# A change to a kernel

A Trainium2 kernel in raw Bass. Each change is traced through the code before it is run; then its result is given, and at the end why.

## The inputs

From the reference program:

~~~python
kernel_name = 'mk_flamingo_gated_d1_seqx_r4_b667d5'
~~~

The reference program's inputs, by name, type and shape:

~~~text
x: float32 [4, 512, 256]
ctx_1024: float32 [4, 1601, 256]
itok_BxS_0_511: int32 [4, 512]
g_xattn: float32 [1]
g_ffn: float32 [1]
L0_xattn_Wq: float32 [256, 256]
L0_xattn_Wkv: float32 [512, 256]
L0_xattn_Wo: float32 [256, 256]
L0_ffn_gate_w: float32 [8, 256]
L0_ffn_w1: float32 [8, 256, 1024]
L0_ffn_b1: float32 [8, 1024]
L0_ffn_w2: float32 [8, 1024, 256]
L0_ffn_b2: float32 [8, 256]
~~~

## The kernel

This version passes the check below. Parts that the changes do not touch are left out, as marked.

~~~python
from contextlib import ExitStack
import concourse.bass as bass
from concourse import mybir
P = 128
F32 = mybir.dt.float32
F16 = mybir.dt.float16
BF16 = mybir.dt.bfloat16
I32 = mybir.dt.int32
U8 = mybir.dt.uint8
U32 = mybir.dt.uint32
ALU = mybir.AluOpType
ACT = mybir.ActivationFunctionType
AX_X = mybir.AxisListType.X
HEADS, WIN, TOP_K = 16, 4, 2
EPS = 1e-5
MASKED = -3.0e38
X_SCALE, W_SCALE, H_SCALE = 64.0, 64.0, 4.0
def flamingo_layer(nc, x, ctx_in, seg, g_xattn, g_ffn, Wq, Wkv, Wo, gate_w, w1, b1, w2, b2, out):
    B, S, D = x.shape
    CTX = ctx_in.shape[1]
    E, _, F = w1.shape
    T = B * S // P
    TPB = S // P
    HD = D // HEADS
    KC = D // P
    FC = F // P
    NT = T * TOP_K + E - 1
    N_TOK = B * S
    CHUNKS = CTX // P
    UNITS = 4 * E
    UC = KC * F // 2
    assert TPB == 4 and KC == 2 and FC == 8 and T == 16 and UNITS == 2 * T and D == 256
    xd = nc.dram_tensor("tokens_split", (N_TOK + P, 2 * D), F16).ap()
    acc = nc.dram_tensor("rows_sum", (N_TOK + P, D), F32).ap()
    kvd = nc.dram_tensor("keys_values", (B * CTX, 2 * D), F32).ap()
# ... lines 36 to 45 left out
    with ExitStack() as ctx:
        def sb(name, shape, dt):
            return ctx.enter_context(nc.sbuf_tensor(name, shape, dt))
        def sem(name):
            return ctx.enter_context(nc.semaphore(name))
        w_parts = sb("w_parts", [P, UNITS + 2, 2, UC], F16)
        xs = sb("xs", [P, T, D], F32)
# ... lines 53 to 55 left out
        kv3 = sb("kv3", [P, 3, B, 2 * D], BF16)
# ... lines 57 to 66 left out
        xnT = sb("xnT", [P, KC, P], F32)
        aT = sb("aT", [P, KC, P], F32)
        x2 = sb("x2", [P, D], F32)
        x2T = sb("x2T", [P, KC, P], F32)
        xsplit = sb("xsplit", [P, 2, 2 * D], F16)
        ident = sb("ident", [P, P], F32)
        ident16 = sb("ident16", [P, P], F16)
        before = sb("before", [P, P], F16)
# ... lines 75 to 92 left out
        st1 = sb("st1", [P, T, 6], F32)
        mv1 = sb("mv1", [P, T, 2], F32)
        rstd1 = sb("rstd1", [P, T], F32)
        st2 = sb("st2", [P, 6], F32)
        mv2 = sb("mv2", [P, 2, 2], F32)
        var2 = sb("var2", [P, 1], F32)
        rstd2 = sb("rstd2", [P, 2, 1], F32)
        score = sb("score", [P, 2, WIN, HEADS], F32)
# ... lines 101 to 103 left out
        rden = sb("rden", [P, HEADS], F32)
        logit = sb("logit", [P, T, E], F32)
        sel0 = sel[:, 0, :, :].rearrange("p j c -> p (j c)")
        sel1 = sel[:, 1, :, :].rearrange("p j c -> p (j c)")
        wq_raw = sel0[:, 0:512].rearrange("p (o c) -> p o c", o=2)
        wkv_raw = sel0[:, 512:1536].rearrange("p (o c) -> p o c", o=4)
        wo_raw = sel0[:, 1536:2048].rearrange("p (o c) -> p o c", o=2)
        ctx0 = sel1[:, 0:1024].rearrange("p (b d) -> p b d", b=B)
        WkvT = sel1[:, 1024:2048].rearrange("p (k c) -> p k c", k=KC)
        ctx_g = sel1[:, 0:256]
        ctxT_g = sel1[:, 256:512].rearrange("p (k c) -> p k c", k=KC)
        kv_g = sel1[:, 512:1024]
        last_places = w_parts[:, UNITS:UNITS + 2, :, :].rearrange("p u a c -> p (u a c)")
        seg_i = last_places.bitcast(I32)
        kv_rest = xsplit[:, :, :].rearrange("p a c -> p (a c)").bitcast(F32)
        ctxT = [x2T, aT]
        row_hot = sel[:, :, :, :].rearrange("p a j c -> p (a j c)").rearrange("p (n r) -> p n r", r=P)
        kv_words = kv3[:, :, :, :].rearrange("p a b c -> p (a b c)").bitcast(F32)
        col_val = kv_words[:, 0:2 * T * 2 * NT].rearrange("p (n a q) -> p n a q", a=2, q=NT)
        flat_x2T = x2T[:, :, :].rearrange("p k c -> p (k c)")
        flat_aT = aT[:, :, :].rearrange("p k c -> p (k c)")
        spare = seg16[:, :].bitcast(F32)
        def over(i, *dims, spare=spare):
            names = " ".join("abc"[:len(dims)])
            n = 1
            for d in dims:
                n *= d
            return spare[:, i:i + n].rearrange(f"p ({names}) -> p {names}", **dict(zip("abc", dims)))
        r_mx = sb("r_mx", [P, T], F32)
        r_ex = over(0, T, E, spare=x2[:, :])
        r_sum = sb("r_sum", [P, T], F32)
        r_rs = sb("r_rs", [P, T], F32)
        r_p = over(128, T, E, spare=x2[:, :])
        r_m8 = over(0, T, 8)
        r_i8 = over(128, T, 8).bitcast(U32)
        r_i2 = sb("r_i2", [P, T, 2], F32)
        r_oh = over(256, 2, T, E)
        r_m16 = over(192, T, E // 2, spare=flat_x2T).rearrange("p t e -> p (t e)").bitcast(F16).rearrange("p (t e) -> p t e", t=T)
        r_tot = over(512, E, T)
        r_go = sb("r_go", [P, E, T], F32)
        r_inc = over(640, E, T)
        r_exc = over(768, E, T)
        r_ni = sb("r_ni", [P, E], I32)
        r_ti = sb("r_ti", [P, E], I32)
# ... lines 148 to 150 left out
        r_start = sb("r_start", [P, E], F32)
        r_base = over(896, T, E)
        r_tmp = over(0, T, E, spare=xn[:, :])
        r_slot = over(0, 2, T, spare=flat_aT)
        r_si = over(32, 2, T, spare=flat_aT).bitcast(I32)
        r_qi = over(64, 2, T, spare=flat_aT).bitcast(I32)
        r_ri = over(96, 2, T, spare=flat_aT).bitcast(I32)
        r_q = over(128, 2, T, spare=flat_aT)
        r_r = over(160, 2, T, spare=flat_aT)
        r_w = sb("r_w", [P, 2, T], F32)
        r_comb = over(128, T, E, spare=xn[:, :])
        r_combT = last_places[0:E, :].bitcast(F32).rearrange("e (t p) -> e t p", p=P)
        pad_row = sb("pad_row", [P, 1], F32)
        l_empty = flat_x2T[:, 0 * NT:1 * NT]
        l_idx = flat_x2T[:, 1 * NT:2 * NT]
        slot_row = sb("slot_row", [P, NT], I32)
        slot_w = sb("slot_w", [P, NT], F32)
        l_cmp = over(0, NT, E, spare=kv_rest)
        l_e = flat_x2T[:, 2 * NT:3 * NT]
        tile_e = sb("tile_e", [P, NT], I32)
        gcol = sb("gcol", [P, 2, 1], I32)
        scol = sb("scol", [P, 2, 1], I32)
        sel0_16 = sel0.bitcast(F16)
        xg = [sel0_16[:, 512 * i:512 * i + 512] for i in range(2)]
        xT = [sel0_16[:, 1024 + 512 * i:1536 + 512 * i].rearrange("p (a c) -> p a c", a=4) for i in range(2)]
        y_sb = [sel0[:, 1024 + 256 * i:1280 + 256 * i] for i in range(2)]
        h32 = [sel1[:, 1024 * i:1024 * i + 1024] for i in range(2)]
        kv16 = kv_words.bitcast(F16)
        h_hi = [kv16[:, 1024 * i:1024 * i + 1024] for i in range(2)]
        h_lo = [kv16[:, 2048 + 1024 * i:3072 + 1024 * i] for i in range(2)]
        ps = ctx.enter_context(nc.psum_tensor("ps", [P, 8, 512], F32))
        ps_t = ps[:, 0, :]
        ps_q = ps[:, 1, :]
        ps_sel = ps[:, 2:6, :]
        ps_a = ps[:, 6, :]
        ps_o = ps[:, 7, :]
        ps_x16 = ps[:, 0, :].bitcast(F16)
        ps_h = [ps[:, 1:3, :].rearrange("p a c -> p (a c)"), ps[:, 3:5, :].rearrange("p a c -> p (a c)")]
        ps_y = [ps[:, 5, :], ps[:, 6, :]]
        names = """unused x_in0 x_in1 x_in2 x_in3 seg_in wraw_in small_in ctx_in w_in0 w_in1 w_in2 w_in3 consts cast_consts
            seg_cast seg_f segt_ps setup seg_flag gates_t ps_wT ps_small wT small_T ctxT_ps ctxT_sb
            kv_ps kv_hi kv_r kv_mid kv_done
            g_ctx g_ctxT_ps g_ctxT g_kv_ps g_kv g_stored g_col g_rows
            stats1 aggr1 var1 rstd1_ok xn_ok xnT_ps xnT_ok q_ps hot_ok sel_ps sel_ok
            kprod scored masked topped shifted exped summed inverted prob_ok v_ok aT_ps aT_ok o_ps
            x1_ok stats2 aggr2 var2_ok rstd2_ok x2_ok x2hi_ok xsplit_ok xd_out0 xd_out1 x2T_ps x2T_ok logit_ps logit_ok
            w_scaled w_hi_ok0 w_hi_ok1 w_lo_ok0 w_lo_ok1 zero_out
            rt rt_exp rt_ps list_ps combT_ps combT_ok b2_ps acc_ok acc_out
# ... lines 199 to 201 left out
        def wait(eng, name, value):
            if not isinstance(value, int) or value > 0:
                eng.wait_ge(s[name], value)
        def wait_apart(eng, name, value):
            wait(eng, name, value)
            if not isinstance(value, int):
                eng.sem_inc(s["unused"], 1)
        def half_count(t, parity):
            return 8 * (t - parity) + 16
        def attention_steps(eng, step, lead, lag):
            def fixed(t):
                step(t, t % 4, lambda d: 0 <= t + d < T)
            for t in range(-lead, 4):
                fixed(t)
            with eng.Fori(1, 3) as b:
                for k in range(4):
                    step(b * 4 + k, k, lambda d: True)
            for t in range(12, T + lag):
                fixed(t)
        def expert_steps(eng, step, lead, lag):
            def fixed(q):
                step(q, q % 2, lambda d: 0 <= q + d < NT)
            for q in range(-lead, 4):
                fixed(q)
            with eng.Fori(2, (NT - 4) // 2) as i:
                for k in range(2):
                    step(i * 2 + k, k, lambda d: True)
            for q in range((NT - 4) // 2 * 2, NT + lag):
                fixed(q)
        def at(v):
            return slice(v, v + 1) if isinstance(v, int) else bass.ds(v, 1)
        def tile_of(ap, v):
            return ap[:, at(v), :].rearrange("p o c -> p (o c)")
        def spread_mid(ap, n):
            return ap.rearrange("p (o c) -> p o c", o=1).to_broadcast([P, n, ap.shape[1]])
        def raw(u):
            return w_parts[:, at(u + 2), :, :].rearrange("p o a c -> p (o a c)").bitcast(F32)
        def part_of(u, a):
            return w_parts[:, at(u), a, :].rearrange("p o c -> p (o c)")
        def flag(eng):
            eng.wait_ge(s["seg_flag"], 1)
            return eng.value_load(general_i[0:1, 0:1], min_val=0, max_val=1)
        @block.sync
        def _(sp):
# ... lines 246 to 249 left out
            sp.dma_start(wo_raw, Wo.rearrange("(o p) c -> p o c", p=P)).then_inc(s["wraw_in"], 16)
            sp.dma_start(ctx0, ctx_first).then_inc(s["ctx_in"], 16)
            sp.wait_ge(s["consts"], 6)
            sp.dma_start(xd[N_TOK:N_TOK + P, :], zeros[:, :]).then_inc(s["zero_out"], 16)
            sp.dma_start(acc[N_TOK:N_TOK + P, :], zeros[:, :].bitcast(F32)).then_inc(s["zero_out"], 16)
            def chunk(n, row):
                sp.dma_start(ctx_g, ctx_rows[bass.ds(row, P), :]).then_inc(s["g_ctx"], 16)
                sp.wait_ge(s["g_kv"], n + 1)
                sp.dma_start(kvd[bass.ds(row, P), :], kv_g).then_inc(s["g_stored"], 16)
                wait_apart(sp, "g_stored", n * 16 + 16)
            def weights_in(t, k):
                e = t // 2 if isinstance(t, int) else (t - k) // 2 + k // 2
                if k % 2 == 0:
                    src = w1_v[at(e), :, :, :].rearrange("o p k f -> p (o k) f")
                    shape = dict(k=KC)
                else:
                    src = w2_v[at(e), :, :, :].rearrange("o p c n -> p (o c) n")
                    shape = dict(k=FC)
                places = slice(2 * t + 2, 2 * t + 4) if isinstance(t, int) else bass.ds(t * 2 + 2, 2)
                dst = w_parts[:, places, :, :].rearrange("p u a c -> p (u a c)").bitcast(F32)\
                    .rearrange("p (k n) -> p k n", **shape)
                sp.dma_start(dst, src).then_inc(s[f"w_in{k}"], 16)
# ... lines 272 to 274 left out
            with sp.If(general > 0):
                sp.wait_ge(s["kv_done"], B)
                with sp.Fori(0, B) as b:
                    with sp.Fori(0, CHUNKS) as c:
                        chunk(b * (CHUNKS + 1) + c, b * CTX + c * P)
                    chunk(b * (CHUNKS + 1) + CHUNKS, b * CTX + (CTX - P))
            sp.wait_ge(s["seg_cast"], 1)
            def step(t, k, live):
                if live(4):
                    wait_apart(sp, f"w_in{k}", (t - k) * 4 + 16)
                    weights_in(t + 4, k)
                if live(-2):
                    wait_apart(sp, "xsplit_ok", t - 1)
                    sp.dma_start(xd_v[at(t - 2), :, :].rearrange("o p d -> p (o d)"),
                                 xsplit[:, k % 2, :]).then_inc(s[f"xd_out{k % 2}"], 16)
            attention_steps(sp, step, 0, 2)
            for b in range(B):
                sp.wait_ge(s["acc_ok"], TPB * (b + 1))
                sp.dma_start(acc_v[:, TPB * b:TPB * b + TPB, :],
                             xs[:, TPB * b:TPB * b + TPB, :]).then_inc(s["acc_out"], 16)
            sp.wait_ge(s["scattered"], 16 * NT)
            sp.dma_start(out_rows, acc[0:N_TOK, :]).then_inc(s["out_done"], 16)
            sp.wait_ge(s["out_done"], 16)
# ... lines 298 to 301 left out
        def _(pool):
            pool.memset(ident[:, :], 0.0).then_inc(s["consts"], 1)
            pool.memset(before[:, :], 1.0).then_inc(s["consts"], 1)
            pool.memset(ones16[:, :], 1.0).then_inc(s["consts"], 1)
# ... lines 306 to 318 left out
            for b in range(B):
                pool.dma_start(xs[:, TPB * b:TPB * b + TPB, :], x_v[:, TPB * b:TPB * b + TPB, :])\
                    .then_inc(s[f"x_in{b}"], 16)
            pool.wait_ge(s["aggr1"], T)
            pool.tensor_scalar(rstd1[:, :], mv1[:, :, 1], EPS, None, ALU.add).then_inc(s["var1"], 1)
            pool.wait_ge(s["var1"], 1)
            pool.tensor_tensor(rstd1[:, :], rstd1[:, :], half[:, :], ALU.pow).then_inc(s["rstd1_ok"], 1)
            general = flag(pool)
            def step(t, k, live):
                if live(1):
                    with pool.If(general > 0):
                        pool.wait_ge(s["g_stored"], 16 * B * (CHUNKS + 1))
                        pool.wait_ge(s["setup"], 1)
                        wait(pool, "aT_ps", t)
                        for j in range(WIN):
                            pool.tensor_copy(win_col[:, j, :], win_i[:, at(t + 1), j]).then_inc(s["g_col"], 1)
                        wait_apart(pool, "g_col", t * WIN + 2 * WIN)
                        for j in range(WIN):
                            pool.indirect_dma_start(sel[:, (k + 1) % 2, j, :], None, kvd,
                                                    bass.IndirectOffsetOnAxis(win_col[:, j, :], 0))\
                                .then_inc(s["g_rows"], 16)
                        pool.wait_ge(s["g_rows"], t * 16 * WIN + 32 * WIN)
                        for j in range(WIN):
                            pool.sem_inc(s["sel_ok"], 1)
                if live(0):
                    pool.wait_ge(s["w_scaled"], t + 1)
                    pool.tensor_tensor(part_of(t * 2 + 1, 1), raw(t * 2 + 1), part_of(t * 2 + 1, 0), ALU.subtract)\
                        .then_inc(s["w_lo_ok1"], 1)
                    pool.wait_ge(s["prob_ok"], t + 1)
                    v = sel[:, k % 2, :, D:2 * D].rearrange("p j (h d) -> p j h d", d=HD)
                    pr = prob[:, k % 2, :, :].rearrange("p j (h o) -> p j h o", o=1).to_broadcast([P, WIN, HEADS, HD])
                    pool.tensor_tensor(v, v, pr, ALU.mult).then_inc(s["v_ok"], 1)
                if live(-1):
                    n = (k + 1) % 2
                    wait_apart(pool, "aggr2", t)
                    pool.tensor_scalar(var2[:, :], mv2[:, n, 1:2], EPS, None, ALU.add).then_inc(s["var2_ok"], 1)
                    pool.wait_ge(s["var2_ok"], t)
                    pool.tensor_tensor(rstd2[:, n, :], var2[:, :], half[:, 0:1], ALU.pow)\
                        .then_inc(s["rstd2_ok"], 1)
            attention_steps(pool, step, 1, 1)
            for n in range(2):
                pool.wait_ge(s[f"xd_out{n}"], 16 * T // 2)
            pool.wait_ge(s["zero_out"], 32)
            pool.wait_ge(s["rt"], RT_LIST)
            def moe(q, k, live):
                if live(3):
                    n = (k + 1) % 2
                    wait(pool, f"gathered{n}", half_count(q + 1, n))
                    pool.tensor_copy(gcol[:, n, :], slot_row[:, at(q + 3)]).then_inc(s["gcol_ok"], 1)
                    wait(pool, "gcol_ok", q + 4)
                    wait_apart(pool, "xT_ps", q + 2)
                    pool.indirect_dma_start(xg[n], None, xd, bass.IndirectOffsetOnAxis(gcol[:, n, :], 0))\
                        .then_inc(s[f"gathered{n}"], 16)
                if live(-1):
# ... lines 373 to 378 left out
                    wait_apart(pool, "y_ok", q)
                    pool.indirect_dma_start(acc, bass.IndirectOffsetOnAxis(scol[:, n, :], 0), y_sb[n], None,
                                            compute_op=ALU.add).then_inc(s["scattered"], 16)
            expert_steps(pool, moe, 3, 1)
            pool.wait_ge(s["scattered"], 16 * NT)
        @block.scalar
        def _(act):
# ... lines 386 to 394 left out
            act.wait_ge(s["ps_wT"], 1)
            act.activation(WqT[:, :, :].rearrange("p k c -> p (k c)"), ps_sel[:, 0, :], ACT.Copy).then_inc(s["wT"], 1)
            act.activation(WkvT[:, 0, :], ps_sel[:, 1, :], ACT.Copy).then_inc(s["wT"], 1)
            act.activation(WkvT[:, 1, :], ps_sel[:, 2, :], ACT.Copy).then_inc(s["wT"], 1)
            act.activation(WoT[:, :, :].rearrange("p k c -> p (k c)"), ps_sel[:, 3, :], ACT.Copy).then_inc(s["wT"], 1)
            act.wait_ge(s["ps_small"], 1)
            act.activation(gateT[:, :, :].rearrange("p k c -> p (k c)"), ps_a[:, 0:KC * E], ACT.Copy)\
                .then_inc(s["small_T"], 1)
            act.activation(b1T[:, :], ps_a[:, 64:64 + E * FC], ACT.Copy).then_inc(s["small_T"], 1)
            for b in range(B):
                act.wait_ge(s["ctxT_ps"], b + 1)
                act.activation(ctxT[b % 2][:, :, :].rearrange("p k c -> p (k c)"),
                               ps[:, b % 2, 0:256], ACT.Copy).then_inc(s["ctxT_sb"], 1)
                act.wait_ge(s["kv_ps"], b + 1)
                act.activation(kv3[:, 0, b, :], ps_o, ACT.Copy).then_inc(s["kv_hi"], 1)
                act.wait_ge(s["kv_r"], b + 1)
                act.activation(kv3[:, 1, b, :], kv_rest, ACT.Copy).then_inc(s["kv_mid"], 1)
            general = flag(act)
            def chunk(n):
                act.wait_ge(s["g_ctxT_ps"], n + 1)
                act.activation(ctxT_g.rearrange("p k c -> p (k c)"), ps_t[:, 0:256], ACT.Copy).then_inc(s["g_ctxT"], 1)
                act.wait_ge(s["g_kv_ps"], n + 1)
                act.activation(kv_g, ps_sel[:, 0, :], ACT.Copy).then_inc(s["g_kv"], 1)
            with act.If(general > 0):
                with act.Fori(0, B * (CHUNKS + 1)) as n:
                    chunk(n)
            def step(t, k, live):
                if live(0):
                    act.wait_ge(s[f"w_in{k}"], (t - k) * 4 + 16)
                    wait_apart(act, "w_lo_ok1", t)
                    act.activation(part_of(t * 2 + 1, 0), raw(t * 2 + 1), ACT.Copy, scale=W_SCALE)\
                        .then_inc(s["w_hi_ok1"], 1)
                    wait_apart(act, "w_hi_ok1", t + 1)
                    act.activation(raw(t * 2 + 1), raw(t * 2 + 1), ACT.Copy, scale=W_SCALE)\
                        .then_inc(s["w_scaled"], 1)
                if live(1):
                    act.wait_ge(s["xnT_ps"], t + 2)
                    wait(act, "q_ps", t + 1)
                    act.activation(xnT[:, :, :].rearrange("p k c -> p (k c)"), ps_t[:, 0:256], ACT.Copy)\
                        .then_inc(s["xnT_ok"], 1)
                if live(-1):
                    act.wait_ge(s["aT_ps"], t)
                    wait(act, "o_ps", t - 1)
                    act.activation(aT[:, :, :].rearrange("p k c -> p (k c)"), ps_a[:, 0:256], ACT.Copy)\
                        .then_inc(s["aT_ok"], 1)
                if live(0):
                    act.wait_ge(s["shifted"], t + 1)
                    act.activation(prob[:, k % 2, :, :].rearrange("p j h -> p (j h)"),
                                   score[:, k % 2, :, :].rearrange("p j h -> p (j h)"), ACT.Exp,
                                   scale=float(HD) ** -0.5).then_inc(s["exped"], 1)
                if live(1):
                    with act.If(general < 1):
                        wait(act, "aT_ps", t)
                        for j in range(WIN):
                            act.wait_ge(s["sel_ps"], t * WIN + (WIN + j + 1))
                            act.activation(sel[:, (k + 1) % 2, j, :], ps_sel[:, j, :], ACT.Copy)\
                                .then_inc(s["sel_ok"], 1)
                if live(0):
                    act.wait_ge(s[f"w_in{k}"], (t - k) * 4 + 16)
                    wait_apart(act, "w_lo_ok0", t)
                    act.activation(part_of(t * 2, 0), raw(t * 2), ACT.Copy, scale=W_SCALE).then_inc(s["w_hi_ok0"], 1)
                if live(-2):
                    act.wait_ge(s["x2T_ps"], t - 1)
                    wait(act, "logit_ps", t - 2)
                    act.activation(x2T[:, :, :].rearrange("p k c -> p (k c)"), ps_t[:, 256:512], ACT.Copy)\
                        .then_inc(s["x2T_ok"], 1)
                    act.wait_ge(s["logit_ps"], t - 1)
                    act.activation(tile_of(logit, t - 2), ps_a[:, 256:256 + E], ACT.Copy).then_inc(s["logit_ok"], 1)
            attention_steps(act, step, 1, 2)
            act.wait_ge(s["rt"], RT_SHIFT)
            act.activation(r_ex[:, :, :], r_tmp[:, :, :], ACT.Exp).then_inc(s["rt_exp"], 1)
            for g in range(4):
                act.wait_ge(s["combT_ps"], g + 1)
                act.activation(r_combT[:, 4 * g:4 * g + 4, :].rearrange("e t p -> e (t p)"), ps_sel[0:E, g, :],
                               ACT.Copy).then_inc(s["combT_ok"], 1)
            def moe(q, k, live):
                if live(0):
                    e = act.value_load(tile_e[0:1, at(q)], min_val=0, max_val=E - 1)
                    biases = b1T[:, bass.ds(e * FC, FC)]
                    wait(act, "hlo_ok", q * 2 - 2)
                    for c in range(FC):
                        if c % 4 == 0:
                            act.wait_ge(s["h_ps"], q * 2 + (c // 4 + 1))
                        act.activation(h32[k][:, c * P:c * P + P], ps_h[k][:, c * P:c * P + P], ACT.Silu,
                                       bias=biases[:, c:c + 1], scale=1.0 / (X_SCALE * W_SCALE))\
                            .then_inc(s["silu_ok"], 1)
            act.wait_ge(s["rt"], RT_LIST)
            expert_steps(act, moe, 0, 0)
        @block.tensor
        def _(pe):
            pe.wait_ge(s["consts"], 8)
            pe.wait_ge(s["wraw_in"], 48)
            for o in range(2):
                for c in range(KC):
                    pe.transpose(ps_sel[:, 0, c * D + o * P:c * D + o * P + P], wq_raw[:, o, c * P:c * P + P], ident[:, :])
                    pe.transpose(ps_sel[:, 3, c * D + o * P:c * D + o * P + P], wo_raw[:, o, c * P:c * P + P], ident[:, :])
            for o in range(4):
                for c in range(KC):
                    mm = pe.transpose(ps_sel[:, 1 + c, o * P:o * P + P], wkv_raw[:, o, c * P:c * P + P], ident[:, :])
            mm.then_inc(s["ps_wT"], 1)
            pe.wait_ge(s["small_in"], 80)
            for c in range(KC):
                pe.transpose(ps_a[:, c * E:c * E + E], gate_raw[:, c * P:c * P + P], ident[0:E, 0:E])
            pe.transpose(ps_a[:, 64:64 + E * FC], b1_raw[:, :], ident[0:E * FC, 0:E * FC]).then_inc(s["ps_small"], 1)
            pe.wait_ge(s["seg_f"], 1)
            pe.wait_ge(s["wT"], 4)
            pe.transpose(ps_sel[:, 3, 0:T], segr[:, :], ident[0:T, 0:T]).then_inc(s["segt_ps"], 1)
            pe.wait_ge(s["ctx_in"], 16)
            for b in range(B):
                wait(pe, "ctxT_sb", b - 1)
                for c in range(KC):
                    mm = pe.transpose(ps[:, b % 2, P * c:P * c + P],
                                      ctx0[:, b, c * P:c * P + P], ident[:, :])
                mm.then_inc(s["ctxT_ps"], 1)
                pe.wait_ge(s["ctxT_sb"], b + 1)
                wait(pe, "kv_r", b)
                for c in range(KC):
                    mm = pe.matmul(ps_o, ctxT[b % 2][:, c, :], WkvT[:, c, :], start=(c == 0), stop=(c == KC - 1))
                mm.then_inc(s["kv_ps"], 1)
            general = flag(pe)
            def chunk(n):
                pe.wait_ge(s["g_ctx"], n * 16 + 16)
                for c in range(KC):
                    mm = pe.transpose(ps_t[:, P * c:P * c + P], ctx_g[:, c * P:c * P + P], ident[:, :])
                mm.then_inc(s["g_ctxT_ps"], 1)
                pe.wait_ge(s["g_ctxT"], n + 1)
                for c in range(KC):
                    mm = pe.matmul(ps_sel[:, 0, :], ctxT_g[:, c, :], WkvT[:, c, :], start=(c == 0), stop=(c == KC - 1))
                mm.then_inc(s["g_kv_ps"], 1)
            with pe.If(general > 0):
                with pe.Fori(0, B * (CHUNKS + 1)) as n:
                    chunk(n)
            pe.wait_ge(s["kv_done"], B)
            pe.wait_ge(s["setup"], 1)
            def step(t, k, live):
                if live(1):
                    pe.wait_ge(s["xn_ok"], t + 2)
                    wait(pe, "xnT_ok", t + 1)
                    for c in range(KC):
                        mm = pe.transpose(ps_t[:, c * P:c * P + P], xn[:, c * P:c * P + P], ident[:, :])
                    mm.then_inc(s["xnT_ps"], 1)
                if live(-1):
                    pe.wait_ge(s["v_ok"], t)
                    wait(pe, "aT_ok", t - 1)
                    wait(pe, "logit_ok", t - 2)
                    for c in range(KC):
                        for j in range(WIN):
                            mm = pe.matmul(ps_a[:, c * P:c * P + P], sel[:, (k + 1) % 2, j, D + c * P:D + c * P + P],
                                           ident[:, :], start=(j == 0), stop=(j == WIN - 1))
                    mm.then_inc(s["aT_ps"], 1)
                if live(1):
                    with pe.If(general < 1):
                        pe.wait_ge(s["hot_ok"], t + 2)
                        for j in range(WIN):
                            wait(pe, "sel_ok", t * WIN + (j + 1))
                            for m in range(3):
                                if isinstance(t, int):
                                    rows = kv3[:, m, (t + 1) // TPB, :]
                                else:
                                    rows = kv3[:, m, bass.ds(pe_batch[0] + (1 if k == 3 else 0), 1), :]\
                                        .rearrange("p o c -> p (o c)")
                                mm = pe.matmul(ps_sel[:, j, :], onehot[:, (k + 1) % 2, j, :], rows,
                                               start=(m == 0), stop=(m == 2))
                            mm.then_inc(s["sel_ps"], 1)
                    pe.wait_ge(s["xnT_ok"], t + 2)
                    wait(pe, "kprod", t + 1)
                    for c in range(KC):
                        mm = pe.matmul(ps_q[:, 0:D], xnT[:, c, :], WqT[:, c, :], start=(c == 0), stop=(c == KC - 1))
                    mm.then_inc(s["q_ps"], 1)
                if live(-1):
                    pe.wait_ge(s["aT_ok"], t)
                    wait(pe, "x1_ok", t - 1)
                    for c in range(KC):
                        mm = pe.matmul(ps_o[:, 0:D], aT[:, c, :], WoT[:, c, :], start=(c == 0), stop=(c == KC - 1))
                    mm.then_inc(s["o_ps"], 1)
                if live(-2):
                    pe.wait_ge(s["x2_ok"], t - 1)
                    for c in range(KC):
                        mm = pe.transpose(ps_t[:, 256 + c * P:256 + c * P + P], x2[:, c * P:c * P + P], ident[:, :])
                    mm.then_inc(s["x2T_ps"], 1)
                    pe.wait_ge(s["x2T_ok"], t - 1)
                    for c in range(KC):
                        mm = pe.matmul(ps_a[:, 256:256 + E], x2T[:, c, :], gateT[:, c, :],
                                       start=(c == 0), stop=(c == KC - 1))
                    mm.then_inc(s["logit_ps"], 1)
            pe_batch = [None]
            def attention_pe():
                def fixed(t):
                    step(t, t % 4, lambda d: 0 <= t + d < T)
                for t in range(-1, 4):
                    fixed(t)
                with pe.Fori(1, 3) as b:
                    pe_batch[0] = b
                    for k in range(4):
                        step(b * 4 + k, k, lambda d: True)
                for t in range(12, T + 2):
                    fixed(t)
# ... lines 592 to 594 left out
            pe.matmul(ps_q[:, 0:P], before[:, :], m16, start=True, stop=True)
            pe.matmul(ps_q[:, P:2 * P], ones16[:, :], m16, start=True, stop=True).then_inc(s["rt_ps"], 1)
            pe.wait_ge(s["rt"], RT_COMB)
            for t in range(T):
# ... lines 599 to 618 left out
            def expert_byte(register):
                return pe.snap(pe.snap(register, min_val=0, max_val=E - 1) * (4 * 2 * UC * 2))
            def weights_at(first, unit, part, column, n):
                return w_bytes[:, bass.ds(first + (((unit * 2 + part) * UC + column) * 2), n * 2)].bitcast(F16)
# ... lines 623 to 671 left out
        def _(dve):
            v = nc.vector
            dve.wait_ge(s["consts"], 13)
            v.tensor_copy(ident16[:, :], ident[:, :]).then_inc(s["cast_consts"], 1)
            v.tensor_copy(iota[:, :], iota_i[:, :]).then_inc(s["cast_consts"], 1)
            v.tensor_copy(part[:, :], part_i[:, :]).then_inc(s["cast_consts"], 1)
            v.tensor_copy(tok1[:, :], tok_i[:, :]).then_inc(s["cast_consts"], 1)
            dve.wait_ge(s["cast_consts"], 4)
            v.tensor_scalar(pad_row[:, :], part[:, 0:1], float(N_TOK + 1), None, ALU.add).then_inc(s["cast_consts"], 1)
            dve.wait_ge(s["seg_in"], 32)
            v.tensor_copy(segr[:, :], segr_i[:, :]).then_inc(s["seg_f"], 1)
            v.tensor_scalar(seg16[:, :], seg_i, 2047.0, -8.0, ALU.min, ALU.max).then_inc(s["seg_cast"], 1)
            dve.wait_ge(s["seg_cast"], 1)
            v.tensor_reduce(seg_max[:, :], seg16[:, :], AX_X, ALU.max).then_inc(s["seg_cast"], 1)
            dve.wait_ge(s["seg_cast"], 2)
            v.tensor_scalar(general_i[:, :], seg_max[:, :], float(P), None, ALU.is_ge).then_inc(s["seg_flag"], 1)
            dve.wait_ge(s["segt_ps"], 1)
            v.tensor_copy(segt[:, :], ps_sel[:, 3, 0:T]).then_inc(s["seg_cast"], 1)
            dve.wait_ge(s["seg_cast"], 3)
            for j in range(WIN):
                v.tensor_scalar(mask[:, :, j], segt[:, :], float(j), MASKED, ALU.is_lt, ALU.mult)
                v.tensor_scalar(win_f[:, :, j], segt[:, :], float(-j), 0.0, ALU.add, ALU.max).then_inc(s["seg_cast"], 1)
            dve.wait_ge(s["seg_cast"], 3 + WIN)
            for b in range(B):
                last = v.tensor_scalar(win_i[:, TPB * b:TPB * b + TPB, :], win_f[:, TPB * b:TPB * b + TPB, :],
                                       float(CTX - 1), float(b * CTX), ALU.min, ALU.add)
            last.then_inc(s["setup"], 1)
            for b in range(B):
                dve.wait_ge(s["kv_hi"], b + 1)
                v.tensor_tensor(kv_rest, ps_o, kv3[:, 0, b, :], ALU.subtract).then_inc(s["kv_r"], 1)
                dve.wait_ge(s["kv_mid"], b + 1)
                v.tensor_tensor(kv3[:, 2, b, :], kv_rest, kv3[:, 1, b, :], ALU.subtract).then_inc(s["kv_done"], 1)
                if b < B - 1:
                    dve.wait_ge(s["kv_done"], b + 1)
            for b in range(B):
                dve.wait_ge(s[f"x_in{b}"], 16)
                for t in range(TPB * b, TPB * b + TPB):
                    v.bn_stats(st1[:, t, :], xs[:, t, :]).then_inc(s["stats1"], 1)
            for t in range(T):
                dve.wait_ge(s["stats1"], t + 1)
                v.bn_aggr(mv1[:, t, :], st1[:, t, :]).then_inc(s["aggr1"], 1)
            dve.wait_ge(s["rstd1_ok"], 1)
            dve.wait_ge(s["gates_t"], 1)
            general = flag(dve)
            def step(t, k, live):
                c, n = k % 2, (k + 1) % 2
                if live(0):
                    keys = sel[:, c, :, 0:D]
                    dve.wait_ge(s["q_ps"], t + 1)
                    dve.wait_ge(s["sel_ok"], t * WIN + WIN)
                    v.tensor_tensor(keys, keys, spread_mid(ps_q[:, 0:D], WIN), ALU.mult).then_inc(s["kprod"], 1)
                if live(-2):
                    dve.wait_ge(s["rstd2_ok"], t - 1)
                    wait(dve, "x2T_ps", t - 2)
                    row = tile_of(xs, t - 2)
                    v.tensor_scalar(x2[:, :], row, mv2[:, c, 0:1], rstd2[:, c, :], ALU.subtract, ALU.mult)\
                        .then_inc(s["x2_ok"], 1)
                if live(0):
                    dve.wait_ge(s["kprod"], t + 1)
                    v.tensor_reduce(score[:, c, :, :], keys.rearrange("p j (h d) -> p j h d", d=HD), AX_X, ALU.add)\
                        .then_inc(s["scored"], 1)
                if live(-2):
                    dve.wait_ge(s["x2_ok"], t - 1)
                    wait(dve, f"xd_out{c}", half_count(t - 4, c))
                    v.tensor_scalar(xsplit[:, c, 0:D], x2[:, :], X_SCALE, None, ALU.mult).then_inc(s["x2hi_ok"], 1)
                if live(0):
                    dve.wait_ge(s["scored"], t + 1)
                    m = tile_of(mask, t).rearrange("p (j o) -> p j o", o=1).to_broadcast([P, WIN, HEADS])
                    v.tensor_tensor(score[:, c, :, :], score[:, c, :, :], m, ALU.add).then_inc(s["masked"], 1)
                if live(-2):
                    dve.wait_ge(s["x2hi_ok"], t - 1)
                    v.scalar_tensor_tensor(out=xsplit[:, c, D:2 * D], in0=x2[:, :], scalar=X_SCALE,
                                           in1=xsplit[:, c, 0:D], op0=ALU.mult, op1=ALU.subtract)\
                        .then_inc(s["xsplit_ok"], 1)
                if live(0):
                    dve.wait_ge(s["masked"], t + 1)
                    v.tensor_reduce(top[:, :], score[:, c, :, :].rearrange("p j h -> p h j"), AX_X, ALU.max)\
                        .then_inc(s["topped"], 1)
                    dve.wait_ge(s["topped"], t + 1)
                    v.tensor_tensor(score[:, c, :, :], score[:, c, :, :], spread_mid(top[:, :], WIN), ALU.subtract)\
                        .then_inc(s["shifted"], 1)
                if live(2):
                    with dve.If(general < 1):
# ... lines 755 to 763 left out
                if live(0):
                    dve.wait_ge(s["exped"], t + 1)
                    v.tensor_reduce(den[:, :], prob[:, c, :, :].rearrange("p j h -> p h j"), AX_X, ALU.add)\
                        .then_inc(s["summed"], 1)
                if live(2):
                    wait(dve, "xnT_ps", t + 2)
                    v.tensor_scalar(xn[:, :], tile_of(xs, t + 2), mv1[:, at(t + 2), 0], rstd1[:, at(t + 2)],
                                    ALU.subtract, ALU.mult).then_inc(s["xn_ok"], 1)
                if live(0):
                    dve.wait_ge(s["summed"], t + 1)
# ... lines 774 to 777 left out
                if live(-1):
                    dve.wait_ge(s["o_ps"], t)
                    row = tile_of(xs, t - 1)
                    v.scalar_tensor_tensor(out=row, in0=ps_o[:, 0:D], scalar=tanh_g[:, 0:1], in1=row,
                                           op0=ALU.mult, op1=ALU.add).then_inc(s["x1_ok"], 1)
                    wait_apart(dve, "x1_ok", t)
                    v.bn_stats(st2[:, :], row).then_inc(s["stats2"], 1)
                    wait_apart(dve, "stats2", t)
                    v.bn_aggr(mv2[:, n, :], st2[:, :]).then_inc(s["aggr2"], 1)
                if live(0):
                    dve.wait_ge(s["w_hi_ok0"], t + 1)
                    v.scalar_tensor_tensor(out=part_of(t * 2, 1), in0=raw(t * 2), scalar=W_SCALE,
                                           in1=part_of(t * 2, 0), op0=ALU.mult, op1=ALU.subtract)\
                        .then_inc(s["w_lo_ok0"], 1)
            attention_steps(dve, step, 2, 2)
            done = [0]
            def link(ins):
                done[0] += 1
                ins.then_inc(s["rt"], 1)
                dve.wait_ge(s["rt"], done[0])
            def by_expert(ap):
                return ap.rearrange("p (t o) -> p t o", o=1).to_broadcast([P, T, E])
            dve.wait_ge(s["logit_ok"], T)
            link(v.tensor_reduce(r_mx[:, :], logit[:, :, :], AX_X, ALU.max))
            link(v.tensor_tensor(r_tmp[:, :, :], logit[:, :, :], by_expert(r_mx[:, :]), ALU.subtract))
            assert done[0] == RT_SHIFT
            dve.wait_ge(s["rt_exp"], 1)
            link(v.tensor_reduce(r_sum[:, :], r_ex[:, :, :], AX_X, ALU.add))
            link(v.reciprocal(r_rs[:, :], r_sum[:, :]))
            link(v.tensor_tensor(r_p[:, :, :], r_ex[:, :, :], by_expert(r_rs[:, :]), ALU.mult))
            for t in range(T):
                ins = v.max(r_m8[:, t, :], r_p[:, t, :])
            link(ins)
# ... lines 811 to 818 left out
            link(ins)
            link(v.tensor_tensor(r_m16[:, :, :], r_oh[:, 0, :, :], r_oh[:, 1, :, :], ALU.add))
            assert done[0] == RT_PAIRS
            for a in range(2):
                ins = v.tensor_scalar(r_w[:, a, :], r_m8[:, :, a], tanh_g[:, 1:2], None, ALU.mult)
            link(ins)
            for a in range(2):
# ... lines 826 to 880 left out
            for t in range(T):
                dve.wait_ge(s["b2_ps"], t + 1)
                bank = ps_a if t % 2 == 0 else ps_t
                v.tensor_tensor(xs[:, t, :], bank[:, 0:D], xs[:, t, :], ALU.add).then_inc(s["acc_ok"], 1)
            def moe(q, k, live):
                if live(0):
# ... lines 887 to 907 left out
RT_SHIFT, RT_PAIRS, RT_COMB, RT_HOT, RT_LIST = 2, 10, 13, 35, 41
_INS = ["x", "ctx_1024", "itok_BxS_0_511", "g_xattn", "g_ffn", "L0_xattn_Wq", "L0_xattn_Wkv", "L0_xattn_Wo",
        "L0_ffn_gate_w", "L0_ffn_w1", "L0_ffn_b1", "L0_ffn_w2", "L0_ffn_b2"]
def kernel(**inputs):
# ... lines 912 to 917 left out
    for name in _INS:
        a = _np.ascontiguousarray(inputs[name])
        arrays[f"in_{name}"] = a
        args.append(nc.dram_tensor(f"in_{name}", a.shape, _mybir.dt.from_np(a.dtype), kind="ExternalInput").ap())
    shape = inputs["x"].shape
    args.append(nc.dram_tensor("out_0", shape, _mybir.dt.float32, kind="ExternalOutput").ap())
# ... lines 924 to 927 left out
~~~

## The check

Each version is built for the chip and then run in the instruction-level simulator with its race detector on. The run must end, and the outputs must be finite and agree with the reference within bounds. A version can fail by a data race, a semaphore race, a deadlock, NaN or inf, wrong values, a read of memory that it has not written, or a refusal by the build. The simulator fills memory that was never written with NaN and refuses most reads of bytes that still belong to an earlier tile.

## Change 1, to the kernel above

~~~diff
--- before.py
+++ after.py
@@ -115,8 +115,8 @@
         kv_g = sel1[:, 512:1024]
         last_places = w_parts[:, UNITS:UNITS + 2, :, :].rearrange("p u a c -> p (u a c)")
         seg_i = last_places.bitcast(I32)
-        kv_rest = xsplit[:, :, :].rearrange("p a c -> p (a c)").bitcast(F32)
-        ctxT = [x2T, aT]
+        kv_rest = [xsplit[:, :, :].rearrange("p a c -> p (a c)").bitcast(F32), sel0[:, 512:1024]]
+        ctxT = [x2T, aT, xnT, sel0[:, 0:256].rearrange("p (k c) -> p k c", k=KC)]
         row_hot = sel[:, :, :, :].rearrange("p a j c -> p (a j c)").rearrange("p (n r) -> p n r", r=P)
         kv_words = kv3[:, :, :, :].rearrange("p a b c -> p (a b c)").bitcast(F32)
         col_val = kv_words[:, 0:2 * T * 2 * NT].rearrange("p (n a q) -> p n a q", a=2, q=NT)
@@ -165,7 +165,7 @@
         l_idx = flat_x2T[:, 1 * NT:2 * NT]
         slot_row = sb("slot_row", [P, NT], I32)
         slot_w = sb("slot_w", [P, NT], F32)
-        l_cmp = over(0, NT, E, spare=kv_rest)
+        l_cmp = over(0, NT, E, spare=kv_rest[0])
         l_e = flat_x2T[:, 2 * NT:3 * NT]
         tile_e = sb("tile_e", [P, NT], I32)
         gcol = sb("gcol", [P, 2, 1], I32)
@@ -184,6 +184,7 @@
         ps_sel = ps[:, 2:6, :]
         ps_a = ps[:, 6, :]
         ps_o = ps[:, 7, :]
+        ps_ctxT = [ps_t, ps_q, ps_o, ps_a]
         ps_x16 = ps[:, 0, :].bitcast(F16)
         ps_h = [ps[:, 1:3, :].rearrange("p a c -> p (a c)"), ps[:, 3:5, :].rearrange("p a c -> p (a c)")]
         ps_y = [ps[:, 5, :], ps[:, 6, :]]
@@ -340,6 +341,11 @@
                         pool.wait_ge(s["g_rows"], t * 16 * WIN + 32 * WIN)
                         for j in range(WIN):
                             pool.sem_inc(s["sel_ok"], 1)
+                if live(-2):
+                    pool.wait_ge(s["x2hi_ok"], t - 1)
+                    n = k % 2
+                    pool.tensor_tensor(xsplit[:, n, D:2 * D], x2[:, :], xsplit[:, n, 0:D], ALU.subtract)\
+                        .then_inc(s["xsplit_ok"], 1)
                 if live(0):
                     pool.wait_ge(s["w_scaled"], t + 1)
                     pool.tensor_tensor(part_of(t * 2 + 1, 1), raw(t * 2 + 1), part_of(t * 2 + 1, 0), ALU.subtract)\
@@ -351,11 +357,11 @@
                 if live(-1):
                     n = (k + 1) % 2
                     wait_apart(pool, "aggr2", t)
-                    pool.tensor_scalar(var2[:, :], mv2[:, n, 1:2], EPS, None, ALU.add).then_inc(s["var2_ok"], 1)
+                    pool.tensor_scalar(var2[:, :], mv2[:, n, 1:2], EPS, X_SCALE ** -2, ALU.add, ALU.mult).then_inc(s["var2_ok"], 1)
                     pool.wait_ge(s["var2_ok"], t)
                     pool.tensor_tensor(rstd2[:, n, :], var2[:, :], half[:, 0:1], ALU.pow)\
                         .then_inc(s["rstd2_ok"], 1)
-            attention_steps(pool, step, 1, 1)
+            attention_steps(pool, step, 1, 2)
             for n in range(2):
                 pool.wait_ge(s[f"xd_out{n}"], 16 * T // 2)
             pool.wait_ge(s["zero_out"], 32)
@@ -403,12 +409,15 @@
             act.activation(b1T[:, :], ps_a[:, 64:64 + E * FC], ACT.Copy).then_inc(s["small_T"], 1)
             for b in range(B):
                 act.wait_ge(s["ctxT_ps"], b + 1)
-                act.activation(ctxT[b % 2][:, :, :].rearrange("p k c -> p (k c)"),
-                               ps[:, b % 2, 0:256], ACT.Copy).then_inc(s["ctxT_sb"], 1)
-                act.wait_ge(s["kv_ps"], b + 1)
-                act.activation(kv3[:, 0, b, :], ps_o, ACT.Copy).then_inc(s["kv_hi"], 1)
-                act.wait_ge(s["kv_r"], b + 1)
-                act.activation(kv3[:, 1, b, :], kv_rest, ACT.Copy).then_inc(s["kv_mid"], 1)
+                act.activation(ctxT[b][:, :, :].rearrange("p k c -> p (k c)"), ps_ctxT[b][:, 0:256], ACT.Copy)\
+                    .then_inc(s["ctxT_sb"], 1)
+            for b in range(B + 1):
+                if b < B:
+                    act.wait_ge(s["kv_ps"], b + 1)
+                    act.activation(kv3[:, 0, b, :], ps_sel[:, b, :], ACT.Copy).then_inc(s["kv_hi"], 1)
+                if b > 0:
+                    act.wait_ge(s["kv_r"], b)
+                    act.activation(kv3[:, 1, b - 1, :], kv_rest[(b - 1) % 2], ACT.Copy).then_inc(s["kv_mid"], 1)
             general = flag(act)
             def chunk(n):
                 act.wait_ge(s["g_ctxT_ps"], n + 1)
@@ -459,7 +468,8 @@
                     act.activation(x2T[:, :, :].rearrange("p k c -> p (k c)"), ps_t[:, 256:512], ACT.Copy)\
                         .then_inc(s["x2T_ok"], 1)
                     act.wait_ge(s["logit_ps"], t - 1)
-                    act.activation(tile_of(logit, t - 2), ps_a[:, 256:256 + E], ACT.Copy).then_inc(s["logit_ok"], 1)
+                    act.activation(tile_of(logit, t - 2), ps_a[:, 256:256 + E], ACT.Copy, scale=1.0 / X_SCALE)\
+                        .then_inc(s["logit_ok"], 1)
             attention_steps(act, step, 1, 2)
             act.wait_ge(s["rt"], RT_SHIFT)
             act.activation(r_ex[:, :, :], r_tmp[:, :, :], ACT.Exp).then_inc(s["rt_exp"], 1)
@@ -500,16 +510,16 @@
             pe.wait_ge(s["wT"], 4)
             pe.transpose(ps_sel[:, 3, 0:T], segr[:, :], ident[0:T, 0:T]).then_inc(s["segt_ps"], 1)
             pe.wait_ge(s["ctx_in"], 16)
+            pe.wait_ge(s["small_T"], 2)
             for b in range(B):
-                wait(pe, "ctxT_sb", b - 1)
                 for c in range(KC):
-                    mm = pe.transpose(ps[:, b % 2, P * c:P * c + P],
-                                      ctx0[:, b, c * P:c * P + P], ident[:, :])
+                    mm = pe.transpose(ps_ctxT[b][:, P * c:P * c + P], ctx0[:, b, c * P:c * P + P], ident[:, :])
                 mm.then_inc(s["ctxT_ps"], 1)
+            pe.wait_ge(s["seg_cast"], 3)
+            for b in range(B):
                 pe.wait_ge(s["ctxT_sb"], b + 1)
-                wait(pe, "kv_r", b)
                 for c in range(KC):
-                    mm = pe.matmul(ps_o, ctxT[b % 2][:, c, :], WkvT[:, c, :], start=(c == 0), stop=(c == KC - 1))
+                    mm = pe.matmul(ps_sel[:, b, :], ctxT[b][:, c, :], WkvT[:, c, :], start=(c == 0), stop=(c == KC - 1))
                 mm.then_inc(s["kv_ps"], 1)
             general = flag(pe)
             def chunk(n):
@@ -525,7 +535,6 @@
                 with pe.Fori(0, B * (CHUNKS + 1)) as n:
                     chunk(n)
             pe.wait_ge(s["kv_done"], B)
-            pe.wait_ge(s["setup"], 1)
             def step(t, k, live):
                 if live(1):
                     pe.wait_ge(s["xn_ok"], t + 2)
@@ -685,6 +694,13 @@
             v.tensor_reduce(seg_max[:, :], seg16[:, :], AX_X, ALU.max).then_inc(s["seg_cast"], 1)
             dve.wait_ge(s["seg_cast"], 2)
             v.tensor_scalar(general_i[:, :], seg_max[:, :], float(P), None, ALU.is_ge).then_inc(s["seg_flag"], 1)
+            for b in range(B):
+                dve.wait_ge(s[f"x_in{b}"], 16)
+                for t in range(TPB * b, TPB * b + TPB):
+                    v.bn_stats(st1[:, t, :], xs[:, t, :]).then_inc(s["stats1"], 1)
+            for t in range(T):
+                dve.wait_ge(s["stats1"], t + 1)
+                v.bn_aggr(mv1[:, t, :], st1[:, t, :]).then_inc(s["aggr1"], 1)
             dve.wait_ge(s["segt_ps"], 1)
             v.tensor_copy(segt[:, :], ps_sel[:, 3, 0:T]).then_inc(s["seg_cast"], 1)
             dve.wait_ge(s["seg_cast"], 3)
@@ -696,20 +712,16 @@
                 last = v.tensor_scalar(win_i[:, TPB * b:TPB * b + TPB, :], win_f[:, TPB * b:TPB * b + TPB, :],
                                        float(CTX - 1), float(b * CTX), ALU.min, ALU.add)
             last.then_inc(s["setup"], 1)
-            for b in range(B):
-                dve.wait_ge(s["kv_hi"], b + 1)
-                v.tensor_tensor(kv_rest, ps_o, kv3[:, 0, b, :], ALU.subtract).then_inc(s["kv_r"], 1)
-                dve.wait_ge(s["kv_mid"], b + 1)
-                v.tensor_tensor(kv3[:, 2, b, :], kv_rest, kv3[:, 1, b, :], ALU.subtract).then_inc(s["kv_done"], 1)
-                if b < B - 1:
-                    dve.wait_ge(s["kv_done"], b + 1)
-            for b in range(B):
-                dve.wait_ge(s[f"x_in{b}"], 16)
-                for t in range(TPB * b, TPB * b + TPB):
-                    v.bn_stats(st1[:, t, :], xs[:, t, :]).then_inc(s["stats1"], 1)
-            for t in range(T):
-                dve.wait_ge(s["stats1"], t + 1)
-                v.bn_aggr(mv1[:, t, :], st1[:, t, :]).then_inc(s["aggr1"], 1)
+            for b in range(B + 1):
+                if b < B:
+                    dve.wait_ge(s["kv_hi"], b + 1)
+                    wait(dve, "kv_done", b - 1)
+                    v.tensor_tensor(kv_rest[b % 2], ps_sel[:, b, :], kv3[:, 0, b, :], ALU.subtract)\
+                        .then_inc(s["kv_r"], 1)
+                if b > 0:
+                    dve.wait_ge(s["kv_mid"], b)
+                    v.tensor_tensor(kv3[:, 2, b - 1, :], kv_rest[(b - 1) % 2], kv3[:, 1, b - 1, :], ALU.subtract)\
+                        .then_inc(s["kv_done"], 1)
             dve.wait_ge(s["rstd1_ok"], 1)
             dve.wait_ge(s["gates_t"], 1)
             general = flag(dve)
@@ -723,6 +735,7 @@
                 if live(-2):
                     dve.wait_ge(s["rstd2_ok"], t - 1)
                     wait(dve, "x2T_ps", t - 2)
+                    wait(dve, "xsplit_ok", t - 2)
                     row = tile_of(xs, t - 2)
                     v.tensor_scalar(x2[:, :], row, mv2[:, c, 0:1], rstd2[:, c, :], ALU.subtract, ALU.mult)\
                         .then_inc(s["x2_ok"], 1)
@@ -733,16 +746,11 @@
                 if live(-2):
                     dve.wait_ge(s["x2_ok"], t - 1)
                     wait(dve, f"xd_out{c}", half_count(t - 4, c))
-                    v.tensor_scalar(xsplit[:, c, 0:D], x2[:, :], X_SCALE, None, ALU.mult).then_inc(s["x2hi_ok"], 1)
+                    v.tensor_copy(xsplit[:, c, 0:D], x2[:, :]).then_inc(s["x2hi_ok"], 1)
                 if live(0):
                     dve.wait_ge(s["scored"], t + 1)
                     m = tile_of(mask, t).rearrange("p (j o) -> p j o", o=1).to_broadcast([P, WIN, HEADS])
                     v.tensor_tensor(score[:, c, :, :], score[:, c, :, :], m, ALU.add).then_inc(s["masked"], 1)
-                if live(-2):
-                    dve.wait_ge(s["x2hi_ok"], t - 1)
-                    v.scalar_tensor_tensor(out=xsplit[:, c, D:2 * D], in0=x2[:, :], scalar=X_SCALE,
-                                           in1=xsplit[:, c, 0:D], op0=ALU.mult, op1=ALU.subtract)\
-                        .then_inc(s["xsplit_ok"], 1)
                 if live(0):
                     dve.wait_ge(s["masked"], t + 1)
                     v.tensor_reduce(top[:, :], score[:, c, :, :].rearrange("p j h -> p h j"), AX_X, ALU.max)\
~~~

### Trace

1. The diff, hunk by hunk.
- `kv_rest` becomes two buffers (`xsplit` as F32, and `sel0[:, 512:1024]`). `ctxT` becomes four (`x2T`, `aT`, `xnT`, `sel0[:, 0:256]`). `l_cmp` uses `kv_rest[0]`.
- `ps_ctxT` names banks 0, 1, 7 and 6.
- Pool gains a `live(-2)` step that writes the low half of `xsplit` from `x2` and increments `xsplit_ok`. `var2` is multiplied by `X_SCALE ** -2`. Pool's lag goes from 1 to 2.
- Scalar: context copies become one loop, followed by a skewed key/value loop over banks 2 to 5. Logits get `scale=1.0 / X_SCALE`.
- Tensor: waits on `small_T` and `seg_cast` are added, transposes and matmuls get separate banks, and the `setup` wait goes.
- Vector: statistics move ahead of `segt_ps`, the key/value loop is skewed, an `xsplit_ok` wait precedes the `x2` write, the high half becomes a copy, and the low-half instruction goes.

2. Do the new `sel0` views overwrite raw weights too early? `wq_raw` is columns 0:512 and `wkv_raw` 512:1536. ACT writes `ctxT[3]` after its `act.wait_ge(s["ps_wT"], 1)`, which follows all the weight transposes. DVE writes `kv_rest[1]` after `kv_hi`, later on the same chain. The next use of `sel0` is the copy for tile 0, behind `sel_ps`, and PE passes `pe.wait_ge(s["kv_done"], B)` first. The general path's gather is behind `g_stored`, and SP waits `kv_done` before any chunk. These views are ordered.

3. PSUM banks. The bank 6 transposes (b=3) need the `gateT` and `b1T` copies finished: `pe.wait_ge(s["small_T"], 2)`. Banks 2 to 5 held `WqT`, `WkvT` and `WoT` data, covered by the `wT` 4 wait. Bank 5 was then reused for `segt`; DVE's copy makes `seg_cast` 3, which PE now awaits. That also covers the bank-5 part of the removed `setup` wait. Context transposes for b use four distinct banks, so ACT reading bank 0 does not meet PE writing bank 1. In the general path the chunk writes bank 2 only after `g_ctx`, behind `kv_done` B, so DVE's last read of bank 2 is over.

4. The skewed loop, by hand. ACT b=0: `kv_hi` 1. DVE b=0: waits `kv_hi` 1, writes `kv_rest[0]`, `kv_r` 1. ACT b=1: `kv_hi` 2, then waits `kv_r` 1, giving `kv_mid` 1. DVE b=1: waits `kv_hi` 2, writes `kv_rest[1]`, `kv_r` 2, waits `kv_mid` 1, giving `kv_done` 1. DVE b=2 waits `kv_hi` 3 and `kv_done` 1, then rewrites `kv_rest[0]`; ACT's read of it is covered by `kv_mid` 1. At b=4 ACT waits `kv_r` 4 and DVE `kv_mid` 4, and `kv_done` reaches 4. No cycle, no overwrite.

5. Can the moved statistics block? They need `x_in0..3`, issued by Pool before its wait on `aggr1`. PE's new `seg_cast` 3 now comes after them, and the printed Pool lines ask nothing of PE before that. Some of Pool's setup lines are left out; nothing printed makes a cycle.

6. Arithmetic. `var2` is (var+EPS)/4096, so its -0.5 power gives 64·rstd if `half` holds -0.5 as its use as a reciprocal root implies. `x2` is 64 times the normalised row, which is what the high half formerly held before rounding. The low half is `x2` minus that. Logits divide by 64. The values agree. Pool's operands (F32 and F16 in, F16 out, all SBUF) match its `part_of(t * 2 + 1, 1)` subtract in form, and none is in PSUM.

7. Does the loop of Pool's new step close? At step t Pool waits `x2hi_ok` t-1 for tile t-2. DVE produces it after `rstd2_ok` t-1, made by Pool at step t-1. DVE's `kprod` for t needs `sel_ok`, supplied in the previous step, and `q_ps`, which PE makes at step t-1. At t=2: `x2hi_ok` 1, tile 0; at t=8: `x2hi_ok` 7, tile 6; at t=17: `x2hi_ok` 16, tile 15. No deadlock appears.

8. WAR on `xsplit`: DVE waits `xd_out` before the high half, and `x2hi_ok` passes that on to Pool, so the low half does not overwrite a buffer that a DMA still reads. SP still sends only after `xsplit_ok` t-1, now incremented by Pool alone.

9. WAR on `x2` inside the loop: DVE has `wait(dve, "xsplit_ok", t - 2)`. At t=3 it waits for 1, tile 0's low half. At t=17 it waits for 15, which covers tile 14 before tile 15 is written. The loop is covered. What covers Pool's read of tile 15?

10. After the loop `x2` is reused: `r_ex = over(0, T, E, spare=x2[:, :])`, columns 0:128 with T·E=128, and `r_p` columns 128:256. ACT writes `r_ex` after `act.wait_ge(s["rt"], RT_SHIFT)`, value 2. DVE reaches 2 after `dve.wait_ge(s["logit_ok"], T)`, then `r_mx` and `r_tmp`. `logit_ok` 16 comes from ACT after `logit_ps` 16, behind PE's `x2_ok` 16 and `x2T_ok` 16. None of these waits for `xsplit_ok` 16.

11. Test other paths. DVE's own t=17 waits are `rstd2_ok`, `x2T_ps` 15, `xsplit_ok` 15, `x2_ok` and `xd_out1` for an earlier tile. ACT at t=17 waits `x2T_ps` and `logit_ps`. The only printed consumers of `xsplit_ok` 16 are SP's store, and through `xd_out` Pool itself. The printed DVE lines from `attention_steps(dve, step, 2, 2)` to `r_p` are complete and hold no such wait. The removed instruction read `x2` on DVE before `rt` was incremented, so DVE's own order had carried this; Pool's read has no corresponding link.

12. So Pool's `tensor_tensor(..., x2[:, :], ...)` for tile 15 and ACT's `Exp` into `x2` columns 0:128 are unordered, as is DVE's write of `r_p`. The Trainium skill's architecture page says the engines run in parallel and synchronise only through semaphores. Timing may usually let Pool finish first, but a race detector judges by the missing order.

13. Weighing: the buffers, banks, counts and scaling otherwise close. The tail reuse of `x2` is missing an order on every schedule, on the normal path. Forecast: the race detector should report Pool's last read of `x2` against the `r_ex` write, a data race.

Verdict before the run: it fails with a data race (chance of passing: 7 in 100).

### Result

The version failed with a data race.

~~~text
RaceCondition: Single-core race (core 0)
WRITE(x2) without proper synchronization with prior op READ(x2) which is Pool instruction #104, but this WRITE is only synchronized with Pool instructions through #103.
Prior Instruction I-1096 :  PL TensorTensor wait:S[x2hi_ok]>=16 out=[dt.float16@xsplit_set+768:[[1024, 128], [1, 256]]] in=[dt.float32@x2_set:[[256, 128], [1, 256]], dt.float16@xsplit_set+512:[[1024, 128], [1, 256]]] op=AluOpType.subtract  update:S[xsplit_ok]++1
Current Instruction I-2024 : ACT Activation wait:S[rt]>=2 out=[dt.float32@x2_set:[[256, 128], [1, 128]]] in=[dt.float32@xn_set:[[256, 128], [1, 128]], 0, 1, 0] func=ActivationFunctionType.Exp  update:S[rt_exp]++1
~~~

## Trying a fix

Step 12 found it. Pool #104, I-1096, reads `x2` for tile 15 at `x2hi_ok` 16; ACT's I-2024 rewrites it at `rt` 2. DVE needs `xsplit_ok` `T` before its first `rt` link, ordering both `r_ex` and DVE's `r_p`; a wait on ACT alone would be less direct.

~~~diff
--- before.py
+++ after.py
@@ -807,4 +807,5 @@
                 return ap.rearrange("p (t o) -> p t o", o=1).to_broadcast([P, T, E])
             dve.wait_ge(s["logit_ok"], T)
+            dve.wait_ge(s["xsplit_ok"], T)
             link(v.tensor_reduce(r_mx[:, :], logit[:, :, :], AX_X, ALU.max))
             link(v.tensor_tensor(r_tmp[:, :, :], logit[:, :, :], by_expert(r_mx[:, :]), ALU.subtract))
~~~

DVE passes the new wait only after Pool's sixteenth subtract, so `rt` 2 carries that order to `Exp`, and DVE's own order carries it to `r_p`. The count is exactly `T`, with no later increment. Pool's last subtract waits only on `x2hi_ok` 16, which DVE has already issued, so no cycle forms. A second fault hidden in later router or expert lines, some left out, remains the main risk, but the change touches little there. Chance of passing: 90 in 100.

The patched version passed the check.

The pass confirms that the one wait closes the reported race and that no further fault shows in the simulator; the patched version was not run on a chip. It cures the fault and keeps the whole change. It gives up a possible overlap of `r_mx` and `r_tmp` with Pool's last subtract. A wait on ACT before `Exp` would keep that overlap, and `rt_exp` would carry the order to `r_p`.

## Why change 1 failed

The rule is from the Trainium skill's architecture page: engines run in parallel and synchronise only through semaphores. Before the change the last `scalar_tensor_tensor` that read `x2` stood on DVE ahead of DVE's own `rt` increments, so the chain to the reuse of `x2` carried its order. On a chip a late Pool read could give tile 15 a wrong low half; how often is not run.

The trace in hindsight. The forecast was right. Steps 9 to 12 decided it: step 9 found the loop's last wait stopping at 15, step 10 found the reuse of `x2`, step 11 the missing link, and step 12 named the pair that was reported. The `r_p` write of step 12 was not reported; the code shows it as open, and the patched version's wait covers it too. Step 5 rested partly on left-out Pool lines and step 6 on an assumed `half` of -0.5; the patched version's pass supports both in the simulator.

To carry over. When a read moves to another engine, follow its buffer past the loop to every later write of those bytes, under whatever name, and check that the final iteration's read is ordered before it. A wait that lags by one inside the loop does not by itself cover the last read.
